# A change to a kernel

A Trainium2 kernel in raw Bass. Each change is traced through the code before it is run; then its result is given, and at the end why.

## The inputs

From the reference program:

~~~python
kernel_name = 'mk_gnn_resnorm_d4_gnn_r8_d2a9d0'
~~~

The reference program's inputs, by name, type and shape:

~~~text
x: float32 [512, 512]
src: int32 [16384]
dst: int32 [16384]
edge_weight: float32 [16384]
L0_gnn_Wqkv: float32 [1536, 512]
L0_gnn_bqkv: float32 [1536]
L0_gnn_Wo: float32 [512, 512]
L0_gnn_bo: float32 [512]
L0_gnn_W1: float32 [512, 512]
L0_gnn_b1: float32 [512]
L0_gnn_g1: float32 [512]
L0_gnn_beta1: float32 [512]
L0_gnn_g2: float32 [512]
L0_gnn_beta2: float32 [512]
L1_gnn_wc: float32 [512, 512]
L1_gnn_wn: float32 [512, 512]
L1_gnn_bias: float32 [512]
L2_gnn_Wq: float32 [512, 512]
L2_gnn_bq: float32 [512]
L2_gnn_Wk: float32 [512, 512]
L2_gnn_bk: float32 [512]
L2_gnn_Wv: float32 [512, 512]
L2_gnn_bv: float32 [512]
L2_gnn_Wo: float32 [512, 512]
L2_gnn_bo: float32 [512]
L2_gnn_W1: float32 [512, 1024]
L2_gnn_b1: float32 [1024]
L2_gnn_W2: float32 [1024, 512]
L2_gnn_b2: float32 [512]
L2_gnn_g1: float32 [512]
L2_gnn_be1: float32 [512]
L2_gnn_g2: float32 [512]
L2_gnn_be2: float32 [512]
L3_gnn_W: float32 [512, 1024]
L3_gnn_b: float32 [512]
~~~

## The kernel

This version passes the check below. Parts that the changes do not touch are left out, as marked.

~~~python
import concourse.bass as bass
from concourse import mybir
from contextlib import ExitStack
FP32 = mybir.dt.float32
BF16 = mybir.dt.bfloat16
FP16 = mybir.dt.float16
I32 = mybir.dt.int32
ALU = mybir.AluOpType
ACT = mybir.ActivationFunctionType
AX = mybir.AxisListType
P = 128
N = 512
D = 512
NB = N // P
H = 8
HD = D // H
E_ = 16384
NT = E_ // P
NG = NT // 2
WIN = 32
NWIN = N // WIN
GI = 4
NI = NG // GI
NEG = -1000000000.0
EPS = 1e-05
SCALE = HD ** -0.5
R = 4
NU = 2 * NB
UN = N // 2
UNIT_HEADS = [0, 2, 4, 6, 1, 3, 5, 7]
def ring_order():
    order = []
    def add(stage, index, engine):
        order.append(((stage,) + tuple(index), engine))
    for b in range(NB):
        add("QT", (b,), "A")
    for b in range(NB):
        add("KT", (b,), "A")
    for b in range(NB):
        add("V", (b,), "A")
    for h in range(H):
        for b in range(NB):
            add("S", (h, b), "A")
    for b in range(NB):
        add("BD", (b,), "D")
    for b in range(NB):
        add("AD", (b,), "A")
    for h in range(H):
        for b in range(NB):
            add("PT", (h, b), "AD"[b % 2])
    for b in range(NB):
        add("OT", (b,), "A")
    for b in range(NB):
        add("WO", (b,), "D")
    for b in range(NB + 1):
        if b < NB:
            add("HT", (b,), "A")
        if b:
            add("W1", (b - 1,), "D")
    for b in range(NB + 1):
        if b < NB:
            add("X1T", (b,), "A")
        if b:
            add("BETA", (b - 1,), "A")
            add("ALPHA", (b - 1,), "D")
    for b in range(NB):
        add("SUM", (b,), "D")
    for b in range(NB):
        add("X2T", (b,), "A")
    for b in range(NB):
        add("KT2", (b,), "A")
    for b in range(NB):
        add("QT2", (b,), "A")
    for b in range(NB):
        add("V2", (b,), "D")
    for u in range(NU):
        for p in range(H // 2):
            add("ST", (u, p), "A")
    for b in range(NB):
        add("OT2", (b,), "A")
    for b in range(NB):
        add("WO2", (b,), "D")
    for b in range(NB):
        add("HT2", (b,), "A")
    for f in range(2 * NB):
        add("FT", (f,), "A")
    for b in range(NB):
        add("FF", (b,), "D")
    for b in range(NB + 1):
        if b < NB:
            add("X3T", (b,), "A")
        if b:
            add("Z1", (b - 1,), "D")
    for b in range(NB):
        add("NST", (b,), "A")
    for b in range(NB):
        add("Z2", (b,), "D")
    return order
ORDER = ring_order()
POS = {name: k for k, (name, _) in enumerate(ORDER)}
EMPTIED = {}
for _k, (_name, _engine) in enumerate(ORDER):
    EMPTIED[_name] = (_engine, 1 + sum(e == _engine for _, e in ORDER[:_k]))
VECTORS_0 = ["bv0", "bo0", "b10", "g10", "be10", "g20", "be20"]
VECTORS_2 = ["bv2", "bo2", "b22", "g12", "be12", "g22", "be22"]
def gnn_program(nc, a, out):
    ctx = ExitStack()
    with ctx:
        def sb(name, shape, dt=FP32):
            return ctx.enter_context(nc.sbuf_tensor(name, shape, dt))
        def sem(name):
            return ctx.enter_context(nc.semaphore(name))
        key_dram = nc.dram_tensor("key_scratch", [NT, P], FP32, kind="Internal").ap()
        X = sb("X", [P, NB, D])
        HH = sb("HH", [P, NB, D])
        RB = sb("RB", [P, NB, D])
        QB = sb("QB", [P, NB, N])
        KB = sb("KB", [P, NB, N])
        VB = sb("VB", [P, NB, D])
        WAF = sb("WAF", [P, 4 * NB * D + 2 * GI * 2 * WIN])
        WA = WAF[:, 0:4 * NB * D].rearrange("p (w b n) -> p w b n", w=4, b=NB)
        XT = WA[:, 3, :, :]
        rhs = WAF[:, :].bitcast(BF16).rearrange("p (t k n) -> p t k n", t=NT + 2 * GI, k=4)
        WB = sb("WB", [P, NB, D])
        WC = sb("WC", [P, NB, D])
        A_SD = sb("A_SD", [P, NB, N])
        W_SD = sb("W_SD", [P, NB, N])
        G = sb("G", [P, E_])
        probs = G[:, :].rearrange("p (k n) -> p k n", n=N)
        wqkv2 = G[:, 0:6144].rearrange("p (w k n) -> p w k n", w=3, k=NB)
        wcn = G[:, 8192:12288].rearrange("p (w k n) -> p w k n", w=2, k=NB)
        w22 = G[:, 12288:16384].rearrange("p (k n) -> p k n", k=2 * NB)
        sT = G[:, 0:8192].rearrange("p (s h n) -> p s h n", s=4, h=H)
        max_tree = G[:, 8192:9216].rearrange("p (h n) -> p h n", h=4)
        sum_tree = G[:, 9216:11264].rearrange("p (s h n) -> p s h n", s=2, h=4)
        share = G[:, 11264:11520]
        NADJ = G[:, 11520:12032].rearrange("p (s n) -> p s n", s=2)
        FT = G[:, 0:4096].rearrange("p (f n) -> p f n", f=2 * NB)
        A_DS = WA[:, 0, :, :]
        B_DS = WA[:, 1, :, :]
        probsT = [XT, WA[:, 2, :, :]]
        vec = sb("vec", [P, 9, D])
        col = sb("col", [P, 6, NB])
        q0s = sb("q0s", [P, 2, NB])
        ident = sb("ident", [P, P])
        ones_row = sb("ones_row", [1, P])
        eps = sb("eps", [P, 1])
        st = sb("st", [P, 2, 8])
        mv = sb("mv", [P, 2, 2])
        sd = sb("sd", [P, 2, 1])
        rstd = sb("rstd", [P, 2, 1])
        nmax = sb("nmax", [P, H * NB])
        psum_of = sb("psum_of", [P, H * NB])
        rsum = sb("rsum", [P, H * NB])
        cnt_s = sb("cnt_s", [P, NB])
        cnt_d = sb("cnt_d", [P, NB])
        rc = sb("rc", [P, 2, NB])
        base_row = sb("base_row", [1, NG + 8])
        base_i = sb("base_i", [1, NG], I32)
        packed_i = sb("packed_i", [1, NI], I32)
        window_i = sb("window_i", [1, NWIN], I32)
        wide_i = sb("wide_i", [1, 1], I32)
        row = sb("row", [1, 4 * P])
        hf = HH[:, :, :].rearrange("p b n -> p (b n)")
        src_i = hf[:, 0:128].bitcast(I32)
        dst_i = hf[:, 128:256].bitcast(I32)
        nat = hf[:, 256:768].rearrange("p (k e) -> p k e", k=4)
        tr = sb("tr", [P, 4, NT + 2 * GI])
        minus_src = sb("minus_src", [P, NT + 2 * GI])
        srcT, dstT, ewT, keyT = (tr[:, k, :] for k in range(4))
        later_mask = hf[:, 768:1024]
        later = hf[:, 1024:1152]
        w_rest = hf[:, 1152:1280]
        dstrel = hf[:, 1280:1280 + NT]
        parts = hf[:, 1408:1408 + 3 * NT // 2].bitcast(BF16).rearrange("p (t k) -> p t k", k=3)
        iota_w = hf[:, 1620:1636].bitcast(FP16)
        mm = hf[:, 1636:1638]
        base_bc = hf[:, 1638:1638 + NG]
        one = sb("one", [P, 1])
        rhs_now = sb("rhs_now", [P, GI, 2, 4, WIN], BF16)
        rf = RB[:, :, :].rearrange("p b n -> p (b n)")
# ... lines 182 to 186 left out
        bank = [ctx.enter_context(nc.psum_tensor(f"bank{i}", [P, 512], FP32)) for i in range(8)]
        ring = bank[4:8]
        group_bank = [bank[i][:, 0:NB * 2 * WIN].rearrange("p (b k n) -> p b k n", b=NB, k=2) for i in range(GI)]
        loads = {}
        def load_sem(name):
            loads[name] = sem("ld_" + name)
            return loads[name]
        ring_full = sem("ring_full")
        act_emptied = sem("act_emptied")
# ... lines 196 to 205 left out
        zeroed = sem("zeroed")
        diag_set = sem("diag_set")
        compared = sem("compared")
        flags_done = sem("flags_done")
        dst_relative = sem("dst_relative")
        src_turned = sem("src_turned")
        windows_ready = sem("windows_ready")
        rhs_pool = sem("rhs_pool")
        rhs_dve = sem("rhs_dve")
        renewed = sem("renewed")
        onehot_act = sem("onehot_act")
        distance_ready = sem("distance_ready")
        rebuild_step = sem("rebuild_step")
        group_full = sem("group_full")
        count_ready = sem("count_ready")
        bias_cleared = sem("bias_cleared")
        group_folded = sem("group_folded")
        group_added = sem("group_added")
        bias_built = sem("bias_built")
        count_built = sem("count_built")
        dve_step = sem("dve_step")
        act_step = sem("act_step")
        pool_step = sem("pool_step")
        row_max = sem("row_max")
        exp_done = sem("exp_done")
        out_full = sem("out_full")
        head_done = sem("head_done")
        out_taken = sem("out_taken")
        stats_ready = sem("stats_ready")
        std_ready = sem("std_ready")
        h_ready = sem("h_ready")
        x_ready = sem("x_ready")
        resid_ready = sem("resid_ready")
        degree_ready = sem("degree_ready")
        centered = sem("centered")
        soft_exp = sem("soft_exp")
        soft_sum = sem("soft_sum")
        soft_ready = sem("soft_ready")
        notadj_ready = sem("notadj_ready")
        out_stored = sem("out_stored")
        block = ctx.enter_context(nc.Block())
        def wait_emptied(eng, name):
            engine, count = EMPTIED[name]
            eng.wait_ge(act_emptied if engine == "A" else dve_emptied, count)
        def wait_full(eng, name):
            eng.wait_ge(ring_full, POS[name] + 1)
        def bank_of(name):
            return ring[POS[name] % R]
        def blocks(w):
            return w.rearrange("(k p) n -> p k n", p=P)
        all_loads = ["src", "dst", "ew", "xT", "wq0", "wk0", "wv0", "x", "wo0", "w10", "wcn", "bias1", "b3",
                     "col", "wqkv2", "wo2", "w12a", "w12b", "w22", "w3a", "w3b"] + VECTORS_0 + VECTORS_2 + \
                    [f"key{c}" for c in range(4)]
        for name in all_loads:
            load_sem(name)
        slot = {v: i for i, v in enumerate(VECTORS_0)} | {v: i for i, v in enumerate(VECTORS_2)} | \
            {"bias1": 7, "b3": 8}
        @block.sync
        def _(sp):
            def load(name, dst, src):
                sp.dma_start(dst, src).then_inc(loads[name], 16)
            def load_vector(name):
                load(name, vec[:, slot[name], :], a[name].partition_broadcast(P))
            load("dst", dst_i, a["dst"].rearrange("(t e) -> t e", e=P))
            load("src", src_i, a["src"].rearrange("(t e) -> t e", e=P))
            load("ew", nat[:, 2, :], a["ew"].rearrange("(t e) -> t e", e=P))
            load("xT", XT[:, :, :], blocks(a["xT"]))
            load("wq0", WA[:, 0, :, :], blocks(a["wqkv0"][:, 0:D]))
            load("col", col[:, :, :], a["cols"].rearrange("p (g k) -> p g k", k=NB))
            sp.wait_ge(key_ready, 1)
            sp.dma_start(key_dram, nat[:, 3, :]).then_inc(key_stored, 16)
            load("wk0", WA[:, 1, :, :], blocks(a["wqkv0"][:, D:2 * D]))
            sp.wait_ge(key_stored, 16)
            flat = key_dram.rearrange("t e -> (t e)")
            for c in range(4):
                load(f"key{c}", G[:, c * 4096:(c + 1) * 4096], flat[c * 4096:(c + 1) * 4096].partition_broadcast(P))
                if c == 0:
                    load("wv0", WA[:, 2, :, :], blocks(a["wqkv0"][:, 2 * D:3 * D]))
                    load("bv0", vec[:, slot["bv0"], :], a["bqkv0"][2 * D:3 * D].partition_broadcast(P))
            load("wo0", WB[:, :, :], blocks(a["wo0"]))
            load("w10", WC[:, :, :], blocks(a["w10"]))
            for v in VECTORS_0[1:] + ["bias1", "b3"]:
                load_vector(v)
            sp.wait_ge(bias_built, 1)
            load("x", X[:, :, :], blocks(a["x"]))
            wait_full(sp, ("BD", NB - 1))
            load("w12b", W_SD[:, :, :], blocks(a["w12"][:, D:2 * D]))
            wait_full(sp, ("PT", H - 1, NB - 1))
            sp.dma_start(wcn[:, 1, :, :], blocks(a["wn"])).then_inc(loads["wcn"], 16)
            sp.dma_start(wcn[:, 0, :, :], blocks(a["wc"])).then_inc(loads["wcn"], 16)
            for k, w in enumerate(("wq2", "wk2", "wv2")):
                sp.dma_start(wqkv2[:, k, :, :], blocks(a[w])).then_inc(loads["wqkv2"], 16)
            wait_full(sp, ("WO", NB - 1))
            load("wo2", WB[:, :, :], blocks(a["wo2"]))
            load("w3a", WA[:, 1, :, :], blocks(a["w3"][0:D, :]))
            load("w3b", WA[:, 2, :, :], blocks(a["w3"][D:2 * D, :]))
            load("w22", w22, a["w22"].rearrange("(k p) n -> p k n", p=P))
            wait_full(sp, ("W1", NB - 1))
            load("w12a", WC[:, :, :], blocks(a["w12"][:, 0:D]))
            sp.wait_ge(x_ready, NB)
            for v in VECTORS_2:
                load_vector(v)
            for b in range(NB):
                sp.wait_ge(h_ready, 2 * NB + b + 1)
                sp.dma_start(out[b * P:(b + 1) * P, :], HH[:, b, :]).then_inc(out_stored, 16)
            sp.wait_ge(out_stored, 16 * NB)
        def tiles_of(c):
            return slice(0, NT) if c is None else slice(c * NT // 4, (c + 1) * NT // 4)
        def windows(eng, c, done=windows_ready):
            n = tiles_of(c).stop - tiles_of(c).start
            eng.tensor_tensor(rhs[:, tiles_of(c), 0, :],
                              iota_w.rearrange("p (k n) -> p k n", k=1).broadcast_to([P, n, WIN]),
                              dstrel[:, tiles_of(c)].rearrange("p (t k) -> p t k", k=1).broadcast_to([P, n, WIN]),
                              ALU.is_equal).then_inc(done, 1)
        def weights(eng, c, done):
            t = tiles_of(c)
            n = t.stop - t.start
            if c is not None:
                eng.wait_ge(windows_ready, c + 1)
                eng.wait_ge(flags_done, c + 1)
            eng.tensor_tensor(rhs[:, t, 1:4, :], rhs[:, t, 0:1, :].broadcast_to([P, n, 3, WIN]),
                              parts[:, t, :].rearrange("p t (k n) -> p t k n", n=1).broadcast_to([P, n, 3, WIN]),
                              ALU.mult).then_inc(done, 1)
        @block.gpsimd
        def _(pool):
            steps = [0]
            def link(ins):
                steps[0] += 1
                ins.then_inc(pool_step, 1)
                pool.wait_ge(pool_step, steps[0])
            link(pool.memset(ident[:, :], 0.0))
            pool.affine_select(out=ident[:, :], in_=ident[:, :], compare_op=ALU.not_equal, fill=1.0, base=0,
                               pattern=[[-1, P]], channel_multiplier=1).then_inc(consts, 1)
            pool.memset(ones_row[:, :], 1.0).then_inc(consts, 1)
            pool.memset(eps[:, :], EPS).then_inc(consts, 1)
            pool.memset(one[:, :], 1.0).then_inc(consts, 1)
            pool.iota(iota_n[:, :], pattern=[[1, N]], base=0, channel_multiplier=0,
                      allow_small_or_imprecise_dtypes=True).then_inc(consts, 1)
            pool.iota(iota_w, pattern=[[1, WIN]], base=0, channel_multiplier=0,
                      allow_small_or_imprecise_dtypes=True).then_inc(consts, 1)
            link(pool.memset(later_mask, 1.0))
            pool.affine_select(out=later_mask, in_=later_mask, compare_op=ALU.is_gt, fill=0.0, base=0,
                               pattern=[[1, 2 * P]], channel_multiplier=-1).then_inc(consts, 1)
            pool.memset(A_SD[:, :, :], 0.0).then_inc(zeroed, 1)
            link(pool.memset(W_SD[:, :, :], NEG))
            for b in range(NB):
                pool.affine_select(out=W_SD[:, b, :], in_=W_SD[:, b, :], compare_op=ALU.not_equal, fill=0.0,
                                   base=b * P, pattern=[[-1, N]], channel_multiplier=1).then_inc(diag_set, 1)
            pool.iota(window_i[:, :], pattern=[[WIN, NWIN]], base=0, channel_multiplier=0).then_inc(zeroed, 1)
            pool.memset(rhs[:, NT:NT + 2 * GI, :, :], 0.0).then_inc(zeroed, 1)
            pool.wait_ge(consts, 7)
            pool.wait_ge(src_turned, 1)
            for c in range(3):
                weights(pool, c, rhs_pool)
            def add_counts(g, q, base):
                pool.wait_ge(count_ready, g + 1)
                pool.wait_ge(group_added, g + GI)
                win = A_SD[:, :, bass.ds(base, WIN)]
                pool.tensor_tensor(win, win, cnt_g[:, q, :, :], ALU.add).then_inc(group_added, 1)
# ... lines 365 to 380 left out
            def resid(out_, x_, vector):
                pool.tensor_tensor(out_, x_, vec[:, slot[vector], :], ALU.add).then_inc(resid_ready, 1)
# ... lines 383 to 422 left out
        def _(act):
            act.wait_ge(loads["col"], 16)
            act.activation(q0s[:, 0, :], col[:, 0, :], ACT.Copy, scale=SCALE).then_inc(act_step, 1)
            act.activation(q0s[:, 1, :], col[:, 2, :], ACT.Copy, scale=SCALE).then_inc(act_step, 1)
            act.wait_ge(act_step, 2)
            def evac(name, dst, bias=None, scale=1.0, func=ACT.Identity, src=None):
                wait_full(act, name)
                src = bank_of(name)[:, :] if src is None else src(bank_of(name))
                if bias is None:
                    ins = act.activation(dst, src, ACT.Copy, scale=scale)
                else:
                    ins = act.activation(dst, src, func, bias=bias, scale=scale)
                ins.then_inc(act_emptied, 1)
            def turned(name, dst, b):
                evac(name, dst[:, :, b * P:(b + 1) * P], src=lambda t: t[:, :].rearrange("p (k n) -> p k n", k=NB))
            n_std = [0]
            def std():
                act.wait_ge(stats_ready, n_std[0] + 1)
                k = n_std[0] % 2
                act.activation(sd[:, k, :], mv[:, k, 1:2], ACT.Sqrt, bias=eps[:, :]).then_inc(std_ready, 1)
                n_std[0] += 1
            def norms_ahead(b, n):
                for _ in range(n if b + 1 < NB else 0):
                    std()
            for b in range(NB):
                evac(("QT", b), QB[:, b, :], bias=q0s[:, 0, b:b + 1], scale=SCALE)
            for b in range(NB):
                evac(("KT", b), KB[:, b, :], bias=col[:, 1, b:b + 1])
            def groups(q):
                return 2 if q == GI - 2 else 1
            def src_distance(t, q):
                act.activation(distance[:, q, :], iota_n[:, :], ACT.Abs, bias=minus_src[:, bass.ds(t, 1)]).then_inc(
                    distance_ready, groups(q))
            def src_onehot(count, q):
                act.wait_ge(distance_ready, count)
                act.activation(oh[:, q, 1, :], distance[:, q, :], ACT.Relu, bias=one[:, :],
                               scale=-1.0).then_inc(onehot_act, groups(q))
# ... lines 460 to 472 left out
            def take_counts(g, t_next, q):
                act.wait_ge(group_full, g + 1)
                act.wait_ge(group_added, g + 1)
                act.activation(cnt_g[:, q, :, :], group_bank[q][:, :, 0, :], ACT.Copy).then_inc(count_ready, 1)
                if q < GI - 1:
                    src_distance(t_next, q)
                    src_onehot(g + (GI + 1), q)
# ... lines 480 to 494 left out
            def exp0(h, b):
                k = h * NB + b
                act.wait_ge(row_max, k + 1)
                act.activation(probs[:, k, :], probs[:, k, :], ACT.Exp, bias=nmax[:, k:k + 1], scale=-1.0,
                               accum_out=psum_of[:, k:k + 1]).then_inc(exp_done, 1)
# ... lines 500 to 509 left out
            for b in range(NB):
                turned(("OT", b), XT, b)
            std()
            for b in range(NB):
                norms_ahead(b, 1)
                turned(("HT", b), XT, b)
            std()
            std()
            for b in range(NB + 1):
                if b < NB:
                    norms_ahead(b, 2)
                    turned(("X1T", b), XT, b)
                if b:
                    evac(("BETA", b - 1), KB[:, b - 1, :])
            for b in range(NB):
                std()
            for b in range(NB):
                turned(("X2T", b), XT, b)
            for b in range(NB):
                evac(("KT2", b), KB[:, b, :], bias=col[:, 3, b:b + 1])
            for b in range(NB):
                evac(("QT2", b), QB[:, b, :], bias=q0s[:, 1, b:b + 1], scale=SCALE)
            def exp2(u):
                act.wait_ge(centered, u + 1)
                act.activation(sT[:, u % 4, :, :], sT[:, u % 4, :, :], ACT.Exp).then_inc(soft_exp, 1)
# ... lines 535 to 545 left out
            for b in range(NB):
                turned(("OT2", b), XT, b)
            std()
            for b in range(NB):
                norms_ahead(b, 1)
                turned(("HT2", b), XT, b)
            for f in range(2 * NB):
                evac(("FT", f), FT[:, f, :], bias=col[:, 4 + f // NB, f % NB:f % NB + 1], func=ACT.Relu)
            std()
            std()
            for b in range(NB):
                norms_ahead(b, 2)
                turned(("X3T", b), XT, b)
            for b in range(NB):
                evac(("NST", b), QB[:, b, :])
# ... lines 561 to 563 left out
        def _(dve):
            steps = [0]
            def link(ins):
                steps[0] += 1
                ins.then_inc(dve_step, 1)
                dve.wait_ge(dve_step, steps[0])
# ... lines 570 to 643 left out
            def renew(t, q):
                for j in range(1 + q // (GI - 1)):
                    dve.tensor_scalar(oh[:, q, j, :], iota_n[:, :], srcT[:, bass.ds(t + j, 1)], None, ALU.is_equal)
                dve.tensor_copy(rhs_now[:, q, :, :, :], rhs[:, bass.ds(t, 2), :, :]).then_inc(renewed, 1)
# ... lines 648 to 650 left out
            def window_start(word, q):
                return dve.snap((((word >> (7 * q)) & 127) * 4).with_bounds(min_val=0, max_val=N - WIN))
            def clear(g, q, base):
                win = W_SD[:, :, bass.ds(base, WIN)]
                dve.wait_ge(count_ready, g + 1)
                dve.wait_ge(group_folded, g + GI)
                dve.scalar_tensor_tensor(out=win, in0=cnt_g[:, q, :, :], scalar=0.0, in1=win,
                                         op0=ALU.is_equal, op1=ALU.mult).then_inc(bias_cleared, 1)
                return win
            def fold(g, t_next, q, win):
                dve.wait_ge(bias_cleared, g + 1)
                dve.tensor_tensor(win, win, group_bank[q][:, :, 1, :], ALU.add).then_inc(group_folded, 1)
                renew(t_next, q)
# ... lines 664 to 698 left out
            def row_least(h, b):
                k = h * NB + b
                dve.tensor_tensor_reduce(out=probs[:, k, :], in0=probs[:, k, :], in1=B_DS[:, b, :],
                                         scale=-1.0, scalar=3.0e38, op0=ALU.add, op1=ALU.min,
                                         accum_out=nmax[:, k:k + 1]).then_inc(row_max, 1)
# ... lines 704 to 729 left out
            for b in range(NB):
                dve.wait_ge(out_full, b + 1)
                dve.tensor_tensor(HH[:, b, :].rearrange("p (h d) -> p h d", h=H),
                                  bank[b][:, :].rearrange("p (h d) -> p h d", h=H),
                                  by_row[:, b, :].rearrange("p (h d) -> p h d", d=1).broadcast_to([P, H, HD]),
                                  ALU.mult).then_inc(out_taken, 1)
            n_ln = [0]
            resids = [0]
            def stats(z):
                k = n_ln[0] % 2
                link(dve.bn_stats(st[:, k, 0:6], z))
                dve.bn_aggr(mv[:, k, :], st[:, k, 0:6]).then_inc(stats_ready, 1)
                dve.wait_ge(std_ready, n_ln[0] + 1)
                link(dve.reciprocal(rstd[:, k, :], sd[:, k, :]))
                n_ln[0] += 1
                return mv[:, k, 0:1], rstd[:, k, :]
            def norm(dst, z, done):
                mu, r = stats(z)
                dve.tensor_scalar(dst, z, mu, r, ALU.subtract, ALU.mult).then_inc(done, 1)
            def norm_affine(dst, z, gain, shift, after):
                mu, r = stats(z)
                link(dve.scalar_tensor_tensor(out=z, in0=z, scalar=mu, in1=vec[:, slot[gain], :],
                                              op0=ALU.subtract, op1=ALU.mult))
                return dve.scalar_tensor_tensor(out=dst, in0=z, scalar=r, in1=shift, op0=ALU.mult, op1=ALU.add)
            def take(name, dst, resid):
                wait_full(dve, name)
                dve.tensor_tensor(dst, bank_of(name)[:, :], resid, ALU.add).then_inc(dve_emptied, 1)
                wait_emptied(dve, name)
            def take_scaled(name, dst, scale, resid):
                wait_full(dve, name)
                dve.scalar_tensor_tensor(out=dst, in0=bank_of(name)[:, :], scalar=scale, in1=resid, op0=ALU.mult,
                                         op1=ALU.add).then_inc(dve_emptied, 1)
                wait_emptied(dve, name)
            for v in ("g10", "be10", "g20"):
                dve.wait_ge(loads[v], 16)
            for b in range(NB):
                dve.wait_ge(resid_ready, b + 1)
                take(("WO", b), HH[:, b, :], RB[:, b, :])
                norm_affine(HH[:, b, :], HH[:, b, :], "g10", vec[:, slot["be10"], :], None).then_inc(h_ready, 1)
            for b in range(NB):
                dve.wait_ge(resid_ready, 2 * NB + b + 1)
                take(("W1", b), HH[:, b, :], RB[:, b, :])
                link(norm_affine(X[:, b, :], HH[:, b, :], "g20", QB[:, b, :], None))
                norm(X[:, b, :], X[:, b, :], x_ready)
            for b in range(NB):
                dve.wait_ge(resid_ready, 3 * NB + b + 1)
                take(("ALPHA", b), RB[:, b, :], RB[:, b, :])
            for b in range(NB):
                take_scaled(("SUM", b), HH[:, b, :], rc[:, 0, b:b + 1], RB[:, b, :])
                norm(X[:, b, :], HH[:, b, :], x_ready)
            dve.wait_ge(loads["bv2"], 16)
            for b in range(NB):
                wait_full(dve, ("V2", b))
                dve.tensor_tensor(VB[:, b, :], bank_of(("V2", b))[:, :], vec[:, slot["bv2"], :],
                                  ALU.add).then_inc(dve_emptied, 1)
            def center(u):
                x = sT[:, u % 4, :, :]
                if u:
                    dve.wait_ge(centered, u)
                wait_emptied(dve, ("ST", u, H // 2 - 1))
                link(dve.tensor_tensor(max_tree[:, :, :], x[:, 0:4, :], x[:, 4:8, :], ALU.max))
                link(dve.tensor_tensor(max_tree[:, 0:2, :], max_tree[:, 0:2, :], max_tree[:, 2:4, :], ALU.max))
                link(dve.tensor_tensor(max_tree[:, 0, :], max_tree[:, 0, :], max_tree[:, 1, :], ALU.max))
                dve.tensor_tensor(x, x, max_tree[:, 0:1, :].broadcast_to([P, H, UN]),
                                  ALU.subtract).then_inc(centered, 1)
            def weigh(u):
                e = sT[:, u % 4, :, :]
                edges = A_DS[:, u // 2, u % 2 * UN:(u % 2 + 1) * UN]
                if u >= 2:
                    dve.wait_ge(head_done, H + u - 2)
                dve.tensor_scalar(NADJ[:, u % 2, :], edges, 0.0, 1.0 / H, ALU.is_equal,
                                  ALU.mult).then_inc(notadj_ready, 1)
                dve.wait_ge(soft_sum, u + 1)
                link(dve.reciprocal(share, sum_tree[:, u % 2, 0, :]))
                link(dve.scalar_tensor_tensor(out=share, in0=edges, scalar=0.0, in1=share, op0=ALU.is_gt,
                                              op1=ALU.mult))
                dve.tensor_tensor(e, e, share.rearrange("p (h n) -> p h n", h=1).broadcast_to([P, H, UN]),
                                  ALU.mult).then_inc(soft_ready, 1)
                dve.wait_ge(soft_ready, u + 1)
            for u in range(NU + 2):
                if u < NU:
                    center(u)
                if u >= 2:
                    weigh(u - 2)
            for v in ("g12", "be12", "g22"):
                dve.wait_ge(loads[v], 16)
            for b in range(NB):
                dve.wait_ge(resid_ready, 4 * NB + b + 1)
                take(("WO2", b), HH[:, b, :], RB[:, b, :])
                norm_affine(HH[:, b, :], HH[:, b, :], "g12", vec[:, slot["be12"], :], None).then_inc(h_ready, 1)
            for b in range(NB):
                dve.wait_ge(resid_ready, 6 * NB + b + 1)
                take(("FF", b), HH[:, b, :], RB[:, b, :])
                link(norm_affine(X[:, b, :], HH[:, b, :], "g22", VB[:, b, :], None))
                norm(X[:, b, :], X[:, b, :], x_ready)
            for b in range(NB):
                dve.wait_ge(resid_ready, 7 * NB + b + 1)
                take(("Z1", b), RB[:, b, :], RB[:, b, :])
            for b in range(NB):
                take_scaled(("Z2", b), HH[:, b, :], rc[:, 1, b:b + 1], RB[:, b, :])
                norm(HH[:, b, :], HH[:, b, :], h_ready)
        @block.tensor
        def _(pe):
            def claim(name):
                k = POS[name]
                if k >= R:
                    wait_emptied(pe, ORDER[k - R][0])
                return bank_of(name)
            def product(name, lhs, rhs_, n_k=NB):
                t = claim(name)
                for k in range(n_k):
                    last = nc.tensor.matmul(t[:, :], lhs(k), rhs_(k), start=(k == 0), stop=(k == n_k - 1))
                last.then_inc(ring_full, 1)
            def turn(name, block_of):
                t = claim(name)
                for k in range(NB):
                    last = nc.tensor.transpose(t[:, k * P:(k + 1) * P], block_of(k), ident[:, :])
                last.then_inc(ring_full, 1)
            def cols(t, k, b):
                return t[:, k, b * P:(b + 1) * P]
            pe.wait_ge(consts, 7)
            pe.wait_ge(tile_ranges, 2)
            for k in range(2):
                last = nc.tensor.matmul(bank[3][0:1, k * P:(k + 1) * P], mm[:, k:k + 1], ident[:, :], start=True,
                                        stop=True)
            last.then_inc(ranges_turned, 1)
            pe.wait_ge(loads["ew"], 16)
            for k in range(4):
                last = nc.tensor.transpose(bank[2][:, k * P:(k + 1) * P], nat[:, k, :], ident[:, :])
            last.then_inc(edges_turned, 1)
            pe.wait_ge(base_ready, 1)
            nc.tensor.matmul(bank[3][:, 2 * P:2 * P + NG], ones_row[:, :], base_row[:, 0:NG], start=True,
                             stop=True).then_inc(base_spread, 1)
            pe.wait_ge(loads["xT"], 16)
            pe.wait_ge(loads["wq0"], 16)
            for b in range(NB):
                product(("QT", b), lambda k: cols(WA[:, 0, :, :], k, b), lambda k: XT[:, k, :])
            pe.wait_ge(loads["wk0"], 16)
            for b in range(NB):
                product(("KT", b), lambda k: cols(WA[:, 1, :, :], k, b), lambda k: XT[:, k, :])
            pe.wait_ge(loads["wv0"], 16)
            pe.wait_ge(loads["bv0"], 16)
            for b in range(NB):
                t = claim(("V", b))
                nc.tensor.matmul(t[:, :], ones_row[:, :], vec[0:1, slot["bv0"], :], start=True, stop=False)
                for k in range(NB):
                    last = nc.tensor.matmul(t[:, :], cols(XT, k, b), WA[:, 2, k, :], start=False, stop=(k == NB - 1))
                last.then_inc(ring_full, 1)
            wait_emptied(pe, ("KT", NB - 1))
# ... lines 879 to 881 left out
                    nc.tensor.matmul(claim(("S", h, b))[:, :], QB[r, h // 2, b * P:(b + 1) * P], KB[r, h // 2, :],
                                     start=True, stop=True).then_inc(ring_full, 1)
# ... lines 884 to 910 left out
            for b in range(NB):
                turn(("BD", b), lambda k: cols(W_SD, k, b))
            pe.wait_ge(count_built, 1)
            for b in range(NB):
                turn(("AD", b), lambda k: cols(A_SD, k, b))
            wait_emptied(pe, ("V", NB - 1))
            for h in range(H + 1):
                if h < H:
                    for b in range(NB):
                        pe.wait_ge(exp_done, h * NB + b + 1)
                        turn(("PT", h, b), lambda k: cols(probs, h * NB + b, k))
                if h == 0:
                    continue
                g = h - 1
                wait_emptied(pe, ("PT", g, NB - 2))
                wait_emptied(pe, ("PT", g, NB - 1))
                for b in range(NB):
                    for m in range(NB):
                        last = nc.tensor.matmul(bank[b][:, g * HD:(g + 1) * HD],
                                                probsT[g % 2][:, m, b * P:(b + 1) * P],
                                                VB[:, m, g * HD:(g + 1) * HD], start=(m == 0), stop=(m == NB - 1))
                    if g == H - 1:
                        last.then_inc(out_full, 1)
                if g < H - 1:
                    last.then_inc(head_done, 1)
            for b in range(NB):
                pe.wait_ge(out_taken, b + 1)
                turn(("OT", b), lambda k: cols(HH, b, k))
            pe.wait_ge(loads["wo0"], 16)
            for b in range(NB):
                wait_emptied(pe, ("OT", b))
                product(("WO", b), lambda k: cols(XT, k, b), lambda k: WB[:, k, :])
            pe.wait_ge(loads["w10"], 16)
            for b in range(NB + 1):
                if b < NB:
                    pe.wait_ge(h_ready, b + 1)
                    turn(("HT", b), lambda k: cols(HH, b, k))
                if b:
                    wait_emptied(pe, ("HT", b - 1))
                    product(("W1", b - 1), lambda k: cols(XT, k, b - 1), lambda k: WC[:, k, :])
            pe.wait_ge(loads["wcn"], 32)
            for b in range(NB + 1):
                if b < NB:
                    pe.wait_ge(x_ready, b + 1)
                    turn(("X1T", b), lambda k: cols(X, b, k))
                if b:
                    wait_emptied(pe, ("X1T", b - 1))
                    product(("BETA", b - 1), lambda k: cols(XT, k, b - 1), lambda k: wcn[:, 1, k, :])
                    product(("ALPHA", b - 1), lambda k: cols(XT, k, b - 1), lambda k: wcn[:, 0, k, :])
            wait_emptied(pe, ("BETA", NB - 1))
            for b in range(NB):
                product(("SUM", b), lambda k: cols(A_DS, k, b), lambda k: KB[:, k, :])
            for b in range(NB):
                pe.wait_ge(x_ready, NB + b + 1)
                turn(("X2T", b), lambda k: cols(X, b, k))
            wait_emptied(pe, ("X2T", NB - 1))
            pe.wait_ge(loads["wqkv2"], 48)
            for b in range(NB):
                product(("KT2", b), lambda k: cols(wqkv2[:, 1, :, :], k, b), lambda k: XT[:, k, :])
            for b in range(NB):
                product(("QT2", b), lambda k: cols(wqkv2[:, 0, :, :], k, b), lambda k: XT[:, k, :])
            for b in range(NB):
                product(("V2", b), lambda k: cols(XT, k, b), lambda k: wqkv2[:, 2, k, :])
            def heads_out(u):
                m = u // 2
                pe.wait_ge(notadj_ready, u + 1)
                pe.wait_ge(soft_ready, u + 1)
                for j in range(2):
                    b = u % 2 * 2 + j
                    n = slice(j * P, (j + 1) * P)
                    def others(start, stop):
                        return nc.tensor.matmul(bank[b][:, :], NADJ[:, u % 2, n], VB[:, m, :], start=start,
                                                stop=stop, skip_group_check=True)
                    if m < NB - 1:
                        others(m == 0, False)
                    for i, h in enumerate(UNIT_HEADS):
                        last = nc.tensor.matmul(bank[b][:, h * HD:(h + 1) * HD], sT[:, u % 4, i, n],
                                                VB[:, m, h * HD:(h + 1) * HD], start=False, stop=False,
                                                skip_group_check=True)
                    if m == NB - 1:
                        others(False, True).then_inc(out_full, 1)
                if m < NB - 1:
                    last.then_inc(head_done, 1)
            wait_emptied(pe, ("KT2", NB - 1))
            wait_emptied(pe, ("QT2", NB - 1))
            for u in range(NU + 3):
                if u < NU:
                    m, n = u // 2, slice(u % 2 * UN, (u % 2 + 1) * UN)
                    for p in range(H // 2):
                        t = claim(("ST", u, p))
                        for i, h in enumerate(UNIT_HEADS[2 * p:2 * p + 2]):
                            r = slice((h % 2) * HD, (h % 2 + 1) * HD)
                            last = nc.tensor.matmul(t[:, i * UN:(i + 1) * UN], KB[r, h // 2, m * P:(m + 1) * P],
                                                    QB[r, h // 2, n], start=True, stop=True)
                        last.then_inc(ring_full, 1)
                if u == 3:
                    wait_emptied(pe, ("V2", NB - 1))
                if u >= 3:
                    heads_out(u - 3)
            for b in range(NB):
                pe.wait_ge(out_taken, NB + b + 1)
                turn(("OT2", b), lambda k: cols(HH, b, k))
            pe.wait_ge(loads["wo2"], 16)
            for b in range(NB):
                wait_emptied(pe, ("OT2", b))
                product(("WO2", b), lambda k: cols(XT, k, b), lambda k: WB[:, k, :])
            for b in range(NB):
                pe.wait_ge(h_ready, NB + b + 1)
                turn(("HT2", b), lambda k: cols(HH, b, k))
            wait_emptied(pe, ("HT2", NB - 1))
            pe.wait_ge(loads["w12a"], 16)
            pe.wait_ge(loads["w12b"], 16)
            for f in range(2 * NB):
                w1 = WC if f < NB else W_SD
                product(("FT", f), lambda k: cols(w1, k, f % NB), lambda k: XT[:, k, :])
            wait_emptied(pe, ("FT", 2 * NB - 1))
            pe.wait_ge(loads["w22"], 16)
            for b in range(NB):
                product(("FF", b), lambda k: cols(FT, k, b), lambda k: w22[:, k, :], n_k=2 * NB)
            pe.wait_ge(loads["w3a"], 16)
            for b in range(NB + 1):
                if b < NB:
                    pe.wait_ge(x_ready, 2 * NB + b + 1)
                    turn(("X3T", b), lambda k: cols(X, b, k))
                if b:
                    wait_emptied(pe, ("X3T", b - 1))
                    product(("Z1", b - 1), lambda k: cols(XT, k, b - 1), lambda k: WA[:, 1, k, :])
            for b in range(NB):
                product(("NST", b), lambda k: cols(X, k, b), lambda k: A_SD[:, k, :])
            wait_emptied(pe, ("NST", NB - 1))
            pe.wait_ge(loads["w3b"], 16)
            for b in range(NB):
                product(("Z2", b), lambda k: cols(QB, k, b), lambda k: WA[:, 2, k, :])
def kernel(x, src, dst, edge_weight, L0_gnn_Wqkv, L0_gnn_bqkv, L0_gnn_Wo, L0_gnn_bo, L0_gnn_W1, L0_gnn_b1,
           L0_gnn_g1, L0_gnn_beta1, L0_gnn_g2, L0_gnn_beta2, L1_gnn_wc, L1_gnn_wn, L1_gnn_bias, L2_gnn_Wq,
           L2_gnn_bq, L2_gnn_Wk, L2_gnn_bk, L2_gnn_Wv, L2_gnn_bv, L2_gnn_Wo, L2_gnn_bo, L2_gnn_W1, L2_gnn_b1,
           L2_gnn_W2, L2_gnn_b2, L2_gnn_g1, L2_gnn_be1, L2_gnn_g2, L2_gnn_be2, L3_gnn_W, L3_gnn_b):
    import numpy as np
    import concourse.bacc as bacc
    from concourse.bass_utils import run_bass_kernel_spmd
    def turned(w):
        return np.ascontiguousarray(np.asarray(w).T)
    arrays = {
        "x": x, "xT": turned(x), "src": src, "dst": dst, "ew": edge_weight,
        "wqkv0": turned(L0_gnn_Wqkv), "bqkv0": L0_gnn_bqkv, "wo0": turned(L0_gnn_Wo), "bo0": L0_gnn_bo,
        "w10": turned(L0_gnn_W1), "b10": L0_gnn_b1, "g10": L0_gnn_g1, "be10": L0_gnn_beta1, "g20": L0_gnn_g2,
        "be20": L0_gnn_beta2, "wc": L1_gnn_wc, "wn": L1_gnn_wn, "bias1": L1_gnn_bias,
        "wq2": L2_gnn_Wq, "wk2": L2_gnn_Wk, "wv2": L2_gnn_Wv,
        "bv2": L2_gnn_bv, "wo2": L2_gnn_Wo, "bo2": L2_gnn_bo, "w12": L2_gnn_W1,
        "w22": L2_gnn_W2, "b22": L2_gnn_b2, "g12": L2_gnn_g1, "be12": L2_gnn_be1, "g22": L2_gnn_g2,
        "be22": L2_gnn_be2, "w3": turned(L3_gnn_W), "b3": L3_gnn_b,
    }
    per_feature = [np.asarray(v).reshape(-1, P).T for v in
                   (np.asarray(L0_gnn_bqkv)[:2 * D], L2_gnn_bq, L2_gnn_bk, L2_gnn_b1)]
    arrays["cols"] = np.concatenate(per_feature, axis=1)
    arrays = {f"in_{k}": np.ascontiguousarray(v) for k, v in arrays.items()}
    nc = bacc.Bacc("TRN2", target_bir_lowering=False, num_devices=1)
    aps = {k[3:]: nc.dram_tensor(k, v.shape, mybir.dt.from_np(v.dtype), kind="ExternalInput").ap()
           for k, v in arrays.items()}
    out = nc.dram_tensor("out_x", (N, D), FP32, kind="ExternalOutput").ap()
# ... lines 1071 to 1074 left out
~~~

## The check

Each version is built for the chip and then run in the instruction-level simulator with its race detector on. The run must end, and the outputs must be finite and agree with the reference within bounds. A version can fail by a data race, a semaphore race, a deadlock, NaN or inf, wrong values, a read of memory that it has not written, or a refusal by the build. The simulator fills memory that was never written with NaN and refuses most reads of bytes that still belong to an earlier tile.

## Change 1, to the kernel above

~~~diff
--- before.py
+++ after.py
@@ -67,15 +67,17 @@
         add("SUM", (b,), "D")
     for b in range(NB):
         add("X2T", (b,), "A")
+        if 1 <= b <= 2:
+            add("V2", (b - 1,), "D")
     for b in range(NB):
         add("KT2", (b,), "A")
     for b in range(NB):
         add("QT2", (b,), "A")
-    for b in range(NB):
-        add("V2", (b,), "D")
     for u in range(NU):
         for p in range(H // 2):
             add("ST", (u, p), "A")
+        if 1 <= u <= 2:
+            add("V2", (u + 1,), "D")
     for b in range(NB):
         add("OT2", (b,), "A")
     for b in range(NB):
@@ -127,7 +129,7 @@
         W_SD = sb("W_SD", [P, NB, N])
         G = sb("G", [P, E_])
         probs = G[:, :].rearrange("p (k n) -> p k n", n=N)
-        wqkv2 = G[:, 0:6144].rearrange("p (w k n) -> p w k n", w=3, k=NB)
+        wqk2 = G[:, 0:4096].rearrange("p (w k n) -> p w k n", w=2, k=NB)
         wcn = G[:, 8192:12288].rearrange("p (w k n) -> p w k n", w=2, k=NB)
         w22 = G[:, 12288:16384].rearrange("p (k n) -> p k n", k=2 * NB)
         sT = G[:, 0:8192].rearrange("p (s h n) -> p s h n", s=4, h=H)
@@ -254,7 +256,7 @@
         def blocks(w):
             return w.rearrange("(k p) n -> p k n", p=P)
         all_loads = ["src", "dst", "ew", "xT", "wq0", "wk0", "wv0", "x", "wo0", "w10", "wcn", "bias1", "b3",
-                     "col", "wqkv2", "wo2", "w12a", "w12b", "w22", "w3a", "w3b"] + VECTORS_0 + VECTORS_2 + \
+                     "col", "wqk2", "wv2", "wo2", "w12a", "w12b", "w22", "w3a", "w3b"] + VECTORS_0 + VECTORS_2 + \
                     [f"key{c}" for c in range(4)]
         for name in all_loads:
             load_sem(name)
@@ -293,18 +295,20 @@
             wait_full(sp, ("PT", H - 1, NB - 1))
             sp.dma_start(wcn[:, 1, :, :], blocks(a["wn"])).then_inc(loads["wcn"], 16)
             sp.dma_start(wcn[:, 0, :, :], blocks(a["wc"])).then_inc(loads["wcn"], 16)
-            for k, w in enumerate(("wq2", "wk2", "wv2")):
-                sp.dma_start(wqkv2[:, k, :, :], blocks(a[w])).then_inc(loads["wqkv2"], 16)
+            for k, w in enumerate(("wq2", "wk2")):
+                sp.dma_start(wqk2[:, k, :, :], blocks(a[w])).then_inc(loads["wqk2"], 16)
             wait_full(sp, ("WO", NB - 1))
             load("wo2", WB[:, :, :], blocks(a["wo2"]))
             load("w3a", WA[:, 1, :, :], blocks(a["w3"][0:D, :]))
             load("w3b", WA[:, 2, :, :], blocks(a["w3"][D:2 * D, :]))
             load("w22", w22, a["w22"].rearrange("(k p) n -> p k n", p=P))
             wait_full(sp, ("W1", NB - 1))
-            load("w12a", WC[:, :, :], blocks(a["w12"][:, 0:D]))
+            load("wv2", WC[:, :, :], blocks(a["wv2"]))
             sp.wait_ge(x_ready, NB)
             for v in VECTORS_2:
                 load_vector(v)
+            wait_full(sp, ("V2", NB - 1))
+            load("w12a", WC[:, :, :], blocks(a["w12"][:, 0:D]))
             for b in range(NB):
                 sp.wait_ge(h_ready, 2 * NB + b + 1)
                 sp.dma_start(out[b * P:(b + 1) * P, :], HH[:, b, :]).then_inc(out_stored, 16)
@@ -778,10 +782,12 @@
                 take_scaled(("SUM", b), HH[:, b, :], rc[:, 0, b:b + 1], RB[:, b, :])
                 norm(X[:, b, :], HH[:, b, :], x_ready)
             dve.wait_ge(loads["bv2"], 16)
-            for b in range(NB):
+            def values2(b):
                 wait_full(dve, ("V2", b))
                 dve.tensor_tensor(VB[:, b, :], bank_of(("V2", b))[:, :], vec[:, slot["bv2"], :],
                                   ALU.add).then_inc(dve_emptied, 1)
+            values2(0)
+            values2(1)
             def center(u):
                 x = sT[:, u % 4, :, :]
                 if u:
@@ -809,6 +815,8 @@
             for u in range(NU + 2):
                 if u < NU:
                     center(u)
+                if 1 <= u <= 2:
+                    values2(u + 1)
                 if u >= 2:
                     weigh(u - 2)
             for v in ("g12", "be12", "g22"):
@@ -960,17 +968,21 @@
             wait_emptied(pe, ("BETA", NB - 1))
             for b in range(NB):
                 product(("SUM", b), lambda k: cols(A_DS, k, b), lambda k: KB[:, k, :])
+            def values2(b):
+                wait_emptied(pe, ("X2T", b))
+                product(("V2", b), lambda k: cols(XT, k, b), lambda k: WC[:, k, :])
+            pe.wait_ge(loads["wqk2"], 32)
+            pe.wait_ge(loads["wv2"], 16)
             for b in range(NB):
                 pe.wait_ge(x_ready, NB + b + 1)
                 turn(("X2T", b), lambda k: cols(X, b, k))
+                if 1 <= b <= 2:
+                    values2(b - 1)
             wait_emptied(pe, ("X2T", NB - 1))
-            pe.wait_ge(loads["wqkv2"], 48)
-            for b in range(NB):
-                product(("KT2", b), lambda k: cols(wqkv2[:, 1, :, :], k, b), lambda k: XT[:, k, :])
-            for b in range(NB):
-                product(("QT2", b), lambda k: cols(wqkv2[:, 0, :, :], k, b), lambda k: XT[:, k, :])
-            for b in range(NB):
-                product(("V2", b), lambda k: cols(XT, k, b), lambda k: wqkv2[:, 2, k, :])
+            for b in range(NB):
+                product(("KT2", b), lambda k: cols(wqk2[:, 1, :, :], k, b), lambda k: XT[:, k, :])
+            for b in range(NB):
+                product(("QT2", b), lambda k: cols(wqk2[:, 0, :, :], k, b), lambda k: XT[:, k, :])
             def heads_out(u):
                 m = u // 2
                 pe.wait_ge(notadj_ready, u + 1)
@@ -1003,9 +1015,10 @@
                             last = nc.tensor.matmul(t[:, i * UN:(i + 1) * UN], KB[r, h // 2, m * P:(m + 1) * P],
                                                     QB[r, h // 2, n], start=True, stop=True)
                         last.then_inc(ring_full, 1)
-                if u == 3:
-                    wait_emptied(pe, ("V2", NB - 1))
+                if 1 <= u <= 2:
+                    values2(u + 1)
                 if u >= 3:
+                    wait_emptied(pe, ("V2", (u - 3) // 2))
                     heads_out(u - 3)
             for b in range(NB):
                 pe.wait_ge(out_taken, NB + b + 1)
~~~

### Trace

1. Hunks in order.
- `ring_order`: two `V2` entries move in among the `X2T` entries, two in among the `ST` entries. This changes POS and ring banks (`bank[4:8]`).
- `wqkv2` becomes `wqk2 = G[:, 0:4096]`, two matrices of 2048 columns.
- Load names: `wqk2` and `wv2` replace `wqkv2`.
- SP queue: two loads on `wqk2`; `wv2` goes into WC after `("W1", NB-1)`; `w12a` goes into WC after `("V2", NB-1)`.
- DVE: `values2(b)` writes VB[:, b, :]; it is called for 0 and 1 before the loop over u, and for 2 and 3 inside it.
- PE: `values2(b)` reads XT columns of b and WC. The weight waits move before X2T. The `u == 3` wait becomes `wait_emptied(pe, ("V2", (u - 3) // 2))`.

2. Does PE program order match ORDER? With s = POS of SUM 0, ORDER gives X2T0 s+4, X2T1 s+5, V2 0 s+6, X2T2 s+7, V2 1 s+8, X2T3 s+9, KT2 s+10..13, QT2 s+14..17, ST0 s+18..21, ST1 s+22..25, V2 2 s+26, ST2 s+27..30, V2 3 s+31, ST3 s+32..35.
PE turns X2T0, then X2T1 with `values2(0)`, X2T2 with `values2(1)`, X2T3, KT2, QT2. In the u loop it issues four ST, and after u=1 and u=2 it calls `values2(2)` and `values2(3)`. The sequences agree, so each `ring_full` count names the right product. The Trainium skill's page on TensorE says matmuls complete in program order, so the count is a true completion count.

3. Does DVE empty its entries in ORDER's D order? D entries here are SUM 0..3, V2 0..3, WO2. DVE runs the four `take_scaled`, then `values2(0)`, `values2(1)`, `center(0)`, `center(1)`, `values2(2)`, `center(2)`, `values2(3)`, `weigh(0)`, and later WO2. Neither `center` nor `weigh` increments `dve_emptied`. The relative order of A entries is unchanged as well, so ACT's printed evacuations keep their counts.

4. Can the X2T stretch deadlock? Claims: X2T0 waits SUM0, X2T1 SUM1, V2 0 SUM2, X2T2 SUM3, V2 1 X2T0, X2T3 X2T1, KT2 0 V2 0, KT2 1 X2T2, KT2 2 V2 1, KT2 3 X2T3.
`values2(0)` on PE also waits for X2T0 to be emptied. ACT does four `std()` before any X2T evacuation, and those need DVE's stats on SUM 0..3. All four SUM products were issued before X2T0 and DVE needs no V2 for them, so ACT gets through the four and then empties X2T0. V2 0 is then issued, then X2T2, and V2 1 needs X2T1, which was turned earlier. DVE leaves the SUM loop, waits `loads["bv2"]`, and empties V2 0 and V2 1, which frees KT2 0 and KT2 2. `bv2` comes from SP after `x_ready` reaches NB; SP's new wait on V2 comes after the vector loads. No cycle here.

5. Can the ST stretch deadlock? V2 2 (s+26) claims the bank of ST1.0; ST2.0..2 claim ST1.1..3; ST2.3 claims V2 2; V2 3 claims ST2.0; ST3.0..2 claim ST2.1..3; ST3.3 claims V2 3.
DVE reaches `values2(2)` after `center(1)`, which needs ST1.3 emptied. V2 2 needs only ST1.0 emptied and X2T2. DVE then empties V2 2, PE issues ST2.3, ACT empties it, `center(2)` runs, and `values2(3)` empties V2 3 for ST3.3.
The ACT and pool loops for these units are left out in part. What is printed of `exp2(u)` waits for `centered` u+1. For u=0 and u=1 that increment comes before `values2(2)`; for u=2, before `values2(3)`. An ACT loop that does `exp2(1)` before ST2 is therefore still served. `weigh(0)` waits `soft_sum` 1 after `values2(3)`, and V2 3 itself needs nothing from `weigh`. PE's first `heads_out(0)` comes after ST3. A middle trip, u=5: PE waits V2 1, long emptied, and `heads_out(2)` proceeds on `soft_ready` 3. The last, u=10: (10-3)//2 = 3, `heads_out(7)` with m=3. The order stays acyclic.

6. Is XT valid for each V2? `turned` writes `dst[:, :, b*P:(b+1)*P]`, and V2 b reads `XT[:, k, b*P:(b+1)*P]` for all k, which X2T b alone supplies. `wait_emptied(pe, ("X2T", b))` is the ordering wait. ACT may write columns 256:384 for X2T2 while V2 0 reads columns 0:128; these are disjoint. V2 2 and V2 3 read XT after the QT2 products; the next printed writer is `turned(("OT2", b), XT, b)`, whose PE transpose is issued after the ST loop. Disjointness first, then PE completion order, close it.

7. Who writes WC, and when? The `w10` bytes are last read by W1 3; `wait_full(sp, ("W1", NB - 1))` precedes `load("wv2", WC...)`. PE waits `loads["wv2"]` at 16 before X2T0. The `w12a` load overwrites WC after `wait_full(sp, ("V2", NB - 1))`, so after the last read. PE waits `loads["w12a"]` before FT. The Trainium skill's page on DMA states that two DMAs on one queue are unordered; here wv2's completion reaches SP through PE's wait and `ring_full`, so the two WC writes are ordered by semaphores. The array `a["wv2"]` exists, is D by D, and is not turned, as in the old load of the same matrix.

8. Does SP's later wait hold something else up? After `w12a` only the `h_ready` output stores remain. x_ready and VECTORS_2 come before it. FT is the first consumer and lies after V2 3 on PE. Closed.

9. G overlay: `wqk2` fills columns 0:4096, with wq2 at index 0 and wk2 at index 1. KT2 uses index 1 and QT2 index 0, matching. Two DMAs share the semaphore and the wait is 32, the full sum, so neither can be partial. sT slots 0 and 1 (2048 columns each) overwrite these bytes only after ST products become full, which follow QT2 on PE. Columns 4096:6144 now lose their weight, and slot 2 is first filled by ST evacuation.

10. VB: are writes and reads ordered, given that the single wait for V2 3 is gone? At u=3 and 4 PE waits V2 0 and reads `VB[:, 0, ...]` (m=0); u=5,6 V2 1; u=7,8 V2 2; u=9,10 V2 3. Both `others` and the head matmuls read only VB[:, m]. Each wait is exactly the block read. Old VB readers, layer 0's attention products, finished long before `values2(0)`. Pool's later use of VB as residual with be22 is in left-out lines; the change brings V2's writes no later than the attention reads that need them, and all four waits still precede the end of attention.

11. PSUM and legality: DVE reads one PSUM operand plus an SBUF vector, as legal for VectorE. V2 uses ring banks 4..7 while `heads_out` uses banks 0..3, and each ring reuse goes through `claim`. The first matmul of each V2 has `start=(k == 0)` in a bank with no other open group. No collision.

12. Forecast: the riskiest new access is the WC reuse, wv2 over w10 and then w12a over wv2, closed by `wait_full(sp, ("V2", NB - 1))`. Next is the finer VB wait, closed by `(u - 3) // 2` equalling m. No fault found; only the left-out ACT and pool lines leave doubt. A pass is expected.

Verdict before the run: it passes the check (chance of passing: 92 in 100).

### Result

The version passed the check.

## Why change 1 passed

A near version failed with a data race:

~~~text
RaceCondition: Single-core race (core 0)
READ(G) without proper synchronization with prior op WRITE(G) which is Activation instruction #319, but this READ is only synchronized with Activation instructions through #318.
Prior Instruction I-962 : ACT Activation wait:S[ring_full]>=141 out=[dt.float32@G_set+4608:[[16384, 128], [1, 512]]] in=[dt.float32@bank4_set:[[512, 128], [1, 512]], 0, 1, 0] func=ActivationFunctionType.Copy  update:S[act_emptied]++1
[cut]
~~~

From that version to this one (the hunks that bear on the fault; 2 others are left out):

~~~diff
--- before.py
+++ after.py
@@ -130,5 +130,5 @@
         G = sb("G", [P, E_])
         probs = G[:, :].rearrange("p (k n) -> p k n", n=N)
-        wqkv2 = G[:, 0:6144].rearrange("p (w k n) -> p w k n", w=3, k=NB)
+        wqk2 = G[:, 0:4096].rearrange("p (w k n) -> p w k n", w=2, k=NB)
         wcn = G[:, 8192:12288].rearrange("p (w k n) -> p w k n", w=2, k=NB)
         w22 = G[:, 12288:16384].rearrange("p (k n) -> p k n", k=2 * NB)
@@ -296,6 +296,6 @@
             sp.dma_start(wcn[:, 1, :, :], blocks(a["wn"])).then_inc(loads["wcn"], 16)
             sp.dma_start(wcn[:, 0, :, :], blocks(a["wc"])).then_inc(loads["wcn"], 16)
-            for k, w in enumerate(("wq2", "wk2", "wv2")):
-                sp.dma_start(wqkv2[:, k, :, :], blocks(a[w])).then_inc(loads["wqkv2"], 16)
+            for k, w in enumerate(("wq2", "wk2")):
+                sp.dma_start(wqk2[:, k, :, :], blocks(a[w])).then_inc(loads["wqk2"], 16)
             wait_full(sp, ("WO", NB - 1))
             load("wo2", WB[:, :, :], blocks(a["wo2"]))
@@ -304,8 +304,10 @@
             load("w22", w22, a["w22"].rearrange("(k p) n -> p k n", p=P))
             wait_full(sp, ("W1", NB - 1))
-            load("w12a", WC[:, :, :], blocks(a["w12"][:, 0:D]))
+            load("wv2", WC[:, :, :], blocks(a["wv2"]))
             sp.wait_ge(x_ready, NB)
             for v in VECTORS_2:
                 load_vector(v)
+            wait_full(sp, ("V2", NB - 1))
+            load("w12a", WC[:, :, :], blocks(a["w12"][:, 0:D]))
             for b in range(NB):
                 sp.wait_ge(h_ready, 2 * NB + b + 1)
@@ -969,6 +971,7 @@
             def values2(b):
                 wait_emptied(pe, ("X2T", b))
-                product(("V2", b), lambda k: cols(XT, k, b), lambda k: wqkv2[:, 2, k, :])
-            pe.wait_ge(loads["wqkv2"], 48)
+                product(("V2", b), lambda k: cols(XT, k, b), lambda k: WC[:, k, :])
+            pe.wait_ge(loads["wqk2"], 32)
+            pe.wait_ge(loads["wv2"], 16)
             for b in range(NB):
                 pe.wait_ge(x_ready, NB + b + 1)
~~~

Moving V2 products into the score loop could most easily have broken on the weight they read. `sT` gives each unit 2048 columns of G, so slot 2 is G columns 4096:6144, exactly `wqkv2[:, 2]` in the near version. `values2(3)` runs on PE after the u=2 score products, whose evacuations fill that slot.

The message's write is `G_set+4608`, 512 columns, at `ring_full` 141: ST unit 2, pair 1 (POS 140, `bank4`). The reader is cut; likely it is V2 3's k=1 matmul, which reads columns 4608:5120. V2 3's `claim` waits only for ST unit 2, pair 0, which fits "synchronized with Activation instructions through #318" against writer #319. By the code, pair 0's evacuation would already have replaced columns 4096:4608, so k=0 would read scores whatever the schedule.

Here `lambda k: WC[:, k, :]` takes the weight out of G. `wait_full(sp, ("W1", NB - 1))` protects `w10`'s last read, and `wait_full(sp, ("V2", NB - 1))` keeps `w12a` behind the last V2 read. In the original kernel all V2 products preceded the scores on PE. The rule, from message and code: every overlapping write must be ordered before or after a read, and none may fall between the load of the operand and that read; a further wait before V2 3 would have ended the race but left scores in place of the weight.

On a chip. No chip run of this version is shown, and a pass in the simulator leaves that open.

The trace in hindsight. The forecast was right. Steps 7 and 9 decided it: step 7 closed the WC reuse, and step 9 noted that columns 4096:6144 lose their weight and become slot 2. Step 9 did not say that V2 3 comes after slot 2's first evacuations, so the reason for the move to WC was missed, and step 12 ranked WC reuse as the main risk without it. One statement in step 6 is false: PE issues X2T2 after V2 0, and its evacuation waits for `ring_full`, so ACT cannot write columns 256:384 while V2 0 reads. The evacuation that can overlap V2 0 is X2T1's, in columns 128:256, which are disjoint from 0:128 as well, so the step's conclusion stands. Step 10's remark on Pool's use of VB, and the doubt in steps 5 and 12 about ACT and Pool loops, rested on left-out lines; the pass settles those for the simulator only.

To carry over. When a product is moved later, among stages that fill a shared buffer, compare its operand's column range with each slot written before its new place, and check which evacuations its bank claim actually waits for.
